# A change to a kernel

A Trainium2 kernel in raw Bass. Each change is traced through the code before it is run; then its result is given, and at the end why.

## The inputs

The reference program's inputs, by name, type and shape:

~~~text
x: float32 [2, 1024, 256]
ctx_1024: float32 [2, 77, 256]
g_xattn: float32 [1]
g_ffn: float32 [1]
L0_xattn_Wq: float32 [256, 256]
L0_xattn_bq: float32 [256]
L0_xattn_Wk: float32 [256, 256]
L0_xattn_bk: float32 [256]
L0_xattn_Wv: float32 [256, 256]
L0_xattn_bv: float32 [256]
L0_ffn_gamma: float32 [256]
L0_ffn_beta: float32 [256]
L0_ffn_router_w: float32 [8, 256]
L0_ffn_W1: float32 [8, 256, 1024]
L0_ffn_W2: float32 [8, 1024, 256]
~~~

## The kernel

This version passes the check below. Parts that the changes do not touch are left out, as marked.

~~~python
from contextlib import ExitStack
import concourse.bass as bass
from concourse import mybir
ALU = mybir.AluOpType
ACT = mybir.ActivationFunctionType
AX = mybir.AxisListType
F32, F16, BF16, I32 = mybir.dt.float32, mybir.dt.float16, mybir.dt.bfloat16, mybir.dt.int32
P = 128
B, S, D = 2, 1024, 256
C = 77
KD = D // P
NT = B * S // P
G = 4
NG = NT // G
E, H = 8, 1024
HC = H // P
CX = C + E
TOP = 2
PAIRS = TOP * NT
GAP = 3
TILES = max(GAP * k + min((TOP * B * S + (E - k) * (P - 1)) // P, (E - k) * B * S // P) for k in range(E))
EPS = 1e-5
TEMP = 1.5
BETA = 1.0 / D ** 0.5
FILL = [[0], [1], [2], [], [3]]
ROUTING_UPPER = [4, 5]
LATE_LOWER = [[4], [5], [], [6], [7], [], [8], [9], [], [10], [11], [], [12], [13], [], [14], [15]]
LATE_UPPER = [[n for n in ns if n not in ROUTING_UPPER] for ns in LATE_LOWER]
W_SCALE, X_SCALE, H_SCALE = 64.0, 16.0, 16.0
CHUNK = KD * H
NW = 2 * E
AHEAD = 3
PEELED = len(LATE_LOWER)
WARM = [20, 8, 4, 4, 8, 12, 4]
UNUSED = TOP * B * S
SURE = 37
BODY = 6
def gated_attention_moe(nc, x, ctx, g_x, g_f, wq, bq, wk, bk, wv, bv, gamma, beta, router, w1, w2, out):
    with ExitStack() as stack:
        def sb(name, shape, dt=F32):
            return stack.enter_context(nc.sbuf_tensor(name, shape, dt))
        def sem(name):
            return stack.enter_context(nc.semaphore(name))
        u_rows = nc.dram_tensor("u_rows", [B * S, D], F32, kind="Internal").ap()
        z_rows = nc.dram_tensor("z_rows", [B * S + GAP * P, D], F32, kind="Internal").ap()
        w_rows = nc.dram_tensor("w_rows", [UNUSED + GAP * P, 1], F32, kind="Internal").ap()
        ps = stack.enter_context(nc.psum_tensor("ps", [P, 8, 512], F32))
        w = sb("w", [P, AHEAD * CHUNK + NW * 2 * CHUNK], F16)
        w_hi, w_lo = w[:, 0:NW * 2 * CHUNK], w[:, AHEAD * CHUNK:]
        def raw(n):
            return w_lo[:, n * 2 * CHUNK:(n + 1) * 2 * CHUNK].bitcast(F32)
        def half(which, n):
            return which[:, n * 2 * CHUNK:n * 2 * CHUNK + CHUNK]
        never_loaded = w[:, CHUNK:2 * CHUNK].bitcast(F32)
        setup = sb("setup", [P, 3072])
        xs = sb("xs", [P, NT, D])
        arena = sb("arena", [P, 7168])
        def view(start, cols, dt=F32):
            return arena[:, start:start + cols].bitcast(dt) if dt != F32 else arena[:, start:start + cols]
        xT = view(1024, KD * 512).rearrange("p (k t) -> p k t", k=KD)
        ub = view(3072, 2 * G * D).rearrange("p (n i d) -> p n i d", n=2, i=G)
        pr = view(5120, 2 * G * C).rearrange("p (n i c) -> p n i c", n=2, i=G)
        pT = view(5760, 512)
        wq_sb = setup[:, 0:512].rearrange("p (k n) -> p k n", k=KD)
        wk_sb = setup[:, 512:1024].rearrange("p (k n) -> p k n", k=KD)
        wv_sb = setup[:, 1024:1536].rearrange("p (k n) -> p k n", k=KD)
        wqT = setup[:, 1536:2048].rearrange("p (m d) -> p m d", m=KD)
        xn = [ap.rearrange("p (i d) -> p i d", i=G) for ap in (view(0, G * D), setup[:, 0:G * D])]
        ctxT = setup[:, 2048:2048 + KD * B * C].rearrange("p (k c) -> p k c", k=KD)
        kT = setup[:, 2368:2368 + KD * B * C].rearrange("p (k c) -> p k c", k=KD)
        ctx_sb = never_loaded[:, 0:512].rearrange("p (b d) -> p b d", b=B)
        rows = never_loaded[:, 512:768]
        at_tile = view(0, PAIRS * TILES // 2, BF16).rearrange("p (k t a) -> p k t a", k=TOP, t=NT)
        coded = view(800, PAIRS * 2 * TILES // 2, BF16).rearrange("p (k t c a) -> p k t c a", k=TOP, t=NT, c=2)
        at_lane = view(2400, PAIRS * P // 2, BF16).rearrange("p (n b) -> p n b", n=PAIRS)
        tot = view(4448, E * NT).rearrange("p (e t) -> p e t", e=E)
        cum = view(4576, E * NT).rearrange("p (e t) -> p e t", e=E)
        pos = view(4704, NT * E).rearrange("p (t e) -> p t e", e=E)
        picked = view(4832, PAIRS * E).rearrange("p (k t e) -> p k t e", k=TOP, t=NT)
        ecmp = view(5088, TILES * E)[0:1].rearrange("p (a e) -> p a e", a=TILES)
        slot = view(5488, 3 * PAIRS).rearrange("p (n c) -> p n c", n=3)
        slot_i = view(5584, 3 * PAIRS, I32).rearrange("p (n c) -> p n c", n=3)
        code = view(5680, 2 * TILES).rearrange("p (n c) -> p n c", n=2)
        dstf = view(5780, 2 * TILES).rearrange("p (n c) -> p n c", n=2)
        etab_f = view(5880, TILES)[0:1]
        slot_i2 = view(5930, TILES, I32)
        tile_no = view(6800, TILES)
        unused_row = view(6850, -(-TILES // GAP) * GAP)
        latest_no = view(6904, -(-TILES // GAP) * GAP)
        zeros = view(7112, GAP)
        pair, src, dst = view(6960, TILES, I32), view(7010, TILES, I32), view(7060, TILES, I32)
        ug = view(0, 3 * D).rearrange("p (s d) -> p s d", s=3)
# ... lines 93 to 99 left out
        ident = sb("ident", [P, P])
        before = sb("before", [P, P], BF16)
        ones_b = sb("ones_b", [P, P], BF16)
        ones_f = sb("ones_f", [P, P])
        lane_no = sb("lane_no", [P, P], BF16)
        choice_lane = sb("choice_lane", [P, TOP])
        expert_no = sb("expert_no", [P, G, E])
# ... lines 107 to 123 left out
        def score_bank(g):
            return ps[:, 2 + 4 * (g % 2), 0:G * CX].rearrange("p (i c) -> p i c", i=G)
        lg_x = sb("lg_x", [P, 2, G, E])
        gb16 = sb("gb16", [P, KD, 2])
        stats = sb("stats", [P, G, 6])
        mv = sb("mv", [P, 2, 2, G, 2])
        var1 = sb("var1", [P, 2, G])
        rstd1 = sb("rstd1", [P, 2, G])
        var2 = sb("var2", [P, 2, NG, G])
        rstd2 = sb("rstd2", [P, 2, NG, G])
        less_mean = sb("less_mean", [P, NG, G])
        u_bias = sb("u_bias", [P, NG, G])
        res_scale = sb("res_scale", [P, 3, NG, G])
        x_bias = res_scale[:, 0, 0:2]
        small = sb("small", [P, 4, G])
        lg = sb("lg", [P, G, E])
        top = sb("top", [P, NT, E])
        top_no = sb("top_no", [P, NT, E], mybir.dt.uint32)
        sel = sb("sel", [P, TOP, NT, E])
        sel_sum = sb("sel_sum", [P, NT * E], BF16)
        edge = sb("edge", [P, E + 1])
        ecnt = sb("ecnt", [P, 4, E])
        ecnt_i = sb("ecnt_i", [P, 2, E], I32)
        slot_w = sb("slot_w", [P, 3])
        etab = sb("etab", [1, TILES + 1], I32)
        smx = sb("smx", [P, 2, NT])
        wts = sb("wts", [P, TOP, NT])
        x_in = [sem(f"x_in{g}") for g in range(NG)]
        rows_in, wq_in, wk_in, wv_in, vectors_in = (sem(n) for n in ("rows_in", "wq_in", "wk_in", "wv_in", "vectors_in"))
        x_biased = sem("x_biased")
        w_in = [sem(f"w_in{n}") for n in range(NW)]
        const_made, const_chain, edge_made, pad_written = (
            sem(n) for n in ("const_made", "const_chain", "edge_made", "pad_written"))
        w_hi_made, w_lo_made = sem("w_hi_made"), sem("w_lo_made")
        setup_pe, setup_copied, vectors_made = sem("setup_pe"), sem("setup_copied"), sem("vectors_made")
        ident_made, gates_made = sem("ident_made"), sem("gates_made")
        stats1, pow1, xn_made = sem("stats1"), sem("pow1"), sem("xn_made")
        x_turned, xT_made = sem("x_turned"), sem("xT_made")
        scored, centred, exped = sem("scored"), sem("centred"), sem("exped")
        p_turned, pT_made, attended = sem("p_turned"), sem("pT_made"), sem("attended")
        x2_made, stats2, pow_chain, pow2, pow3, u_made = (sem(n) for n in ("x2_made", "stats2", "pow_chain", "pow2", "pow3", "u_made"))
        warm_made, res_coded = sem("warm_made"), sem("res_coded")
        u_written = [sem(f"u_written{g}") for g in range(NG)]
        rg_summed, rg_centred, u_logits_read = sem("rg_summed"), sem("rg_centred"), sem("u_logits_read")
        logits_done, ranked = sem("logits_done"), sem("ranked")
        counted, coded_made, coded_out, index_made = (sem(n) for n in ("counted", "coded_made", "coded_out", "index_made"))
        res_made = sem("res_made")
        w_centred, w_exped = sem("w_centred"), sem("w_exped")
        at_tile_made, lanes_made, etab_made, codes_made = (
            sem(n) for n in ("at_tile_made", "lanes_made", "etab_made", "codes_made"))
        dve_step = sem("dve_step")
        gathered = [sem(f"gathered{s}") for s in range(3)]
        scattered = [sem(f"scattered{s}") for s in range(3)]
        uT_ready, xf_made, xh_made, x_ready = sem("uT_ready"), sem("xf_made"), sem("xh_made"), sem("x_ready")
        h_ready, silu_done = sem("h_ready"), sem("silu_done")
        hh_made, split_done = sem("hh_made"), sem("split_done")
        y_ready, y_out = sem("y_ready"), sem("y_out")
        z_written, weights_made, w_written, dst_made, all_added, out_written = (
            sem(n) for n in ("z_written", "weights_made", "w_written", "dst_made", "all_added", "out_written"))
        weighed = [sem(f"weighed{s}") for s in range(3)]
        w1_in = [sem(f"w1_in{b}") for b in range(2)]
        N_ROWS, N_VECTORS = 6, 3
        N_CONST = 11
        x_view = x.rearrange("b (p i) d -> b p i d", p=P)
        u_view = u_rows.rearrange("(p t) d -> p t d", p=P)
        def group(ap, g):
            return ap[g // 2, :, G * (g % 2):G * (g % 2) + G, :]
        def weight_source(n):
            e = n // 2
            if n % 2 == 0:
                return w1[e].rearrange("(k p) n -> p k n", p=P)
            return w2[e].rearrange("(c p) n -> p c n", p=P)
        def run_tiles(eng, engine, step, finish, more=None):
            for j in range(SURE):
                step(j, j % BODY, j // 3)
            eng.wait_ge(etab_made, 1)
            with eng.If(tiles_used(engine) > SURE):
                if more:
                    more()
                for j in range(SURE, TILES):
                    step(j, j % BODY, j // 3)
                finish(TILES)
            with eng.Else():
                finish(SURE)
        def tiles_used(engine):
            return nc.values_load(etab[0:1, TILES:TILES + 1], engines=(engine,), min_val=0, max_val=TILES,
                                  skip_runtime_bounds_check_because="a count of tiles, which the shapes bound")
        def late(which, j):
            return which[j] if isinstance(j, int) and j < PEELED else []
        block = stack.enter_context(nc.Block())
        @block.sync
        def _(sp):
            def load_x(g):
                sp.dma_start(xs[:, G * g:G * g + G, :], group(x_view, g)).then_inc(x_in[g], 16)
# ... lines 218 to 220 left out
            load_x(1)
            for g in range(2, NG):
                load_x(g)
            def load_weights(n):
                shape = "p (k n) -> p k n"
                sp.dma_start(raw(n).rearrange(shape, k=KD if n % 2 == 0 else HC), weight_source(n)).then_inc(w_in[n], 16)
# ... lines 227 to 234 left out
        def _(pool):
# ... lines 236 to 239 left out
            pool.memset(vectors[:], 0.0).then_inc(vectors_made, 1)
            pool.memset(ones_b[:], 1.0).then_inc(warm_made, 1)
            pool.wait_ge(vectors_made, 1)
            pool.dma_start(bv_sb[0:1], bv.unsqueeze(0)).then_inc(vectors_in, 16)
            pool.dma_start(g_sb[0:1, 0:1], g_x.unsqueeze(0)).then_inc(vectors_in, 16)
            pool.dma_start(g_sb[0:1, 1:2], g_f.unsqueeze(0)).then_inc(vectors_in, 16)
            pool.memset(expo[:], -0.5).then_inc(const_made, 1)
            pool.memset(ones_f[:], 1.0).then_inc(const_made, 1)
            pool.wait_ge(const_made, 1)
            def power_x(g):
                pool.wait_ge(stats1, g + 1)
                pool.tensor_tensor(rstd1[:, g % 2], var1[:, g % 2], expo[:], ALU.pow).then_inc(pow1, 1)
                if g >= 2:
                    pool.wait_ge(pow1, g + 1)
                    pool.tensor_tensor(x_bias[:, g % 2], x_bias[:, g % 2], rstd1[:, g % 2], ALU.mult).then_inc(x_biased, 1)
            def power_x2(g):
                pool.wait_ge(stats2, g + 1)
                pool.tensor_tensor(rstd2[:, 0, g], var2[:, 0, g], expo[:], ALU.pow).then_inc(pow_chain, 1)
                pool.wait_ge(pow_chain, g + 1)
                pool.tensor_tensor(u_bias[:, g], less_mean[:, g], rstd2[:, 0, g], ALU.mult).then_inc(pow2, 1)
                pool.tensor_tensor(rstd2[:, 1, g], var2[:, 1, g], expo[:], ALU.pow).then_inc(pow3, 1)
            power_x(0)
            power_x(1)
            pool.memset(edge[:, 0:1], 0.0).then_inc(edge_made, 1)
            pool.memset(zeros, 0.0).then_inc(edge_made, 1)
            pool.wait_ge(edge_made, 2)
            pool.dma_start(w_rows[UNUSED:UNUSED + GAP * P].rearrange("(p i) o -> p (i o)", p=P),
                           zeros).then_inc(pad_written, 16)
            pool.memset(before[:], 1.0).then_inc(const_chain, 1)
            pool.wait_ge(const_chain, 2)
            pool.affine_select(out=before[:], in_=before[:], compare_op=ALU.is_gt, fill=0.0, base=0,
                               pattern=[[1, P]], channel_multiplier=-1).then_inc(const_made, 1)
            def numbers(ap, pattern, base, channel):
                pool.iota(ap, pattern=pattern, base=base, channel_multiplier=channel,
                          allow_small_or_imprecise_dtypes=True).then_inc(const_made, 1)
            numbers(lane_no[:], [[1, P]], 0, 0)
            numbers(tile_no, [[1, TILES]], 0, 0)
            numbers(latest_no, [[1, -(-TILES // GAP)], [0, GAP]], 0, 0)
            numbers(first_no[:], [[GAP, E]], 0, 0)
            numbers(choice_lane[:], [[P, TOP]], 1, 1)
            numbers(ttile_no[:], [[1, NT]], 0, 0)
            numbers(expert_no[:], [[0, G], [1, E]], 0, 0)
            numbers(unused_row, [[0, -(-TILES // GAP)], [P, GAP]], UNUSED + NT, 1)
            for t in range(NG):
                if t + 2 < NG:
                    power_x(t + 2)
                power_x2(t)
            for k in range(TOP):
                pool.wait_ge(at_tile_made, k + 1)
                pool.tensor_tensor(coded[:, k, :, 1], at_tile[:, k],
                                   ttile_no[:].unsqueeze(2).to_broadcast([P, NT, TILES]), ALU.mult).then_inc(codes_made, 1)
            def gather(j):
                col = min(j, TILES - 1)
                pool.indirect_dma_start(out=ug[:, j % 3], out_offset=None, in_=u_rows,
                                        in_offset=bass.IndirectOffsetOnAxis(ap=src[:, col:col + 1], axis=0)
                                        ).then_inc(gathered[j % 3], 16)
            for g in range(NG):
                pool.wait_ge(u_written[g], 16)
            pool.wait_ge(index_made, 1)
            for j in range(3):
                gather(j)
            def weigh(j):
                pool.indirect_dma_start(out=slot_w[:, j % 3:j % 3 + 1], out_offset=None, in_=w_rows,
                                        in_offset=bass.IndirectOffsetOnAxis(ap=pair[:, j:j + 1], axis=0)
                                        ).then_inc(weighed[j % 3], 16)
# ... lines 305 to 312 left out
            def add_rows(j):
                pool.wait_ge(y_out, j + 1)
                for i in range(GAP) if j == GAP else range(j - 1, j) if j > GAP else ():
                    pool.wait_ge(scattered[i % 3], 16 * (i // 3 + 1))
                pool.indirect_dma_start(out=z_rows, out_offset=bass.IndirectOffsetOnAxis(ap=dst[:, j:j + 1], axis=0),
                                        in_=ys[:, j % 3], in_offset=None, compute_op=ALU.add).then_inc(scattered[j % 3], 16)
            def rows_of(j):
                pool.wait_ge(uT_ready, j - 2)
                gather(j)
# ... lines 322 to 340 left out
            with pool.Else():
                pool.wait_ge(scattered[(SURE - 1) % 3], 16 * ((SURE - 1) // 3 + 1))
                for j in range(SURE, SURE + 2):
                    pool.wait_ge(gathered[j % 3], 16 * (j // 3 + 1))
            pool.memset(edge[:, E:E + 1], 0.0).then_inc(all_added, 1)
        @block.scalar
        def _(act):
            def upper(n):
                act.wait_ge(w_in[n], 16)
                if n >= 2:
                    act.wait_ge(w_lo_made, n - 1)
                act.activation(half(w_hi, n), raw(n), ACT.Copy, scale=W_SCALE).then_inc(w_hi_made, 1)
            def copy(to, of):
                act.activation(to, of, ACT.Copy).then_inc(setup_copied, 1)
            def turned_x(g):
                act.wait_ge(x_turned, g + 1)
                for k in range(KD):
                    act.activation(xT[:, k], ps[:, k], ACT.Copy).then_inc(xT_made, 1)
            def load_rows(to, of):
                act.dma_start(to, of).then_inc(rows_in, 16)
# ... lines 361 to 370 left out
            for k in range(KD):
                act.activation(rg[:, k], cols[:, k, 4:12], ACT.Copy, scale=cols[:, k, 2:3]).then_inc(setup_copied, 1)
            act.wait_ge(setup_pe, 2)
            copy(wqT, ps[:, 4].rearrange("p (m d) -> p m d", m=KD))
            act.wait_ge(setup_pe, 3)
            for m in range(KD):
                act.activation(kT[:, m], ps[:, 5, m * B * C:(m + 1) * B * C], ACT.Identity,
                               bias=cols[:, m, 1:2]).then_inc(setup_copied, 1)
            turned_x(0)
            act.wait_ge(setup_pe, 4)
# ... lines 381 to 384 left out
            copy(r_bias[:], ps[:, 7, 200:208])
            act.activation(gb16[:], cols[:, :, 2:4], ACT.Copy, scale=X_SCALE).then_inc(setup_copied, 1)
            def norm_x(g):
                act.wait_ge(x_biased, g - 1)
                act.wait_ge(x_turned, g - 1)
                for i in range(G):
                    ins = act.activation(xn[g % 2][:, i], xs[:, G * g + i], ACT.Identity, bias=x_bias[:, g % 2, i:i + 1],
                                         scale=rstd1[:, g % 2, i:i + 1])
                ins.then_inc(xn_made, 1)
            def norm_u(g):
                act.wait_ge(pow2, g + 1)
                if g >= 2:
                    act.wait_ge(u_written[g - 2], 16)
                for i in range(G):
                    ins = act.activation(ub[:, g % 2, i], xs[:, G * g + i], ACT.Identity, bias=u_bias[:, g, i:i + 1],
                                         scale=rstd2[:, 0, g, i:i + 1])
                ins.then_inc(u_made, 1)
            def store_u(g):
                act.wait_ge(u_made, g + 1)
                act.dma_start(u_view[:, G * g:G * g + G, :], ub[:, g % 2]).then_inc(u_written[g], 16)
            def exponentials(g):
                act.wait_ge(centred, g + 1)
                for i in range(G):
                    ins = act.activation(pr[:, g % 2, i], score_bank(g)[:, i, 0:C], ACT.Exp, scale=BETA,
                                         bias=small[:, 0, i:i + 1], accum_out=den[:, g % 2, i:i + 1])
                ins.then_inc(exped, 1)
            exponentials(0)
# ... lines 412 to 415 left out
            copy(vT, ps[:, 4, 0:KD * B * C].rearrange("p (k b c) -> p k b c", k=KD, b=B))
            for t in range(NG):
                if t + 1 < NG:
                    turned_x(t + 1)
                if t == 0:
# ... lines 421 to 426 left out
                if t >= 1:
                    norm_u(t - 1)
                    store_u(t - 1)
                if t + 1 < NG:
                    exponentials(t + 1)
                if t + 2 < NG:
                    norm_x(t + 2)
            for n in FILL[NG]:
                upper(n)
            norm_u(NG - 1)
            store_u(NG - 1)
            act.wait_ge(res_coded, 1)
            for t in range(NT):
                act.activation(xs[:, t], xs[:, t], ACT.Identity, bias=res_scale[:, 2, t // G, t % G:t % G + 1],
                               scale=res_scale[:, 1, t // G, t % G:t % G + 1]).then_inc(res_made, 1)
            act.wait_ge(res_made, NT)
            act.dma_start(z_rows[0:B * S].rearrange("(p t) d -> p t d", p=P), xs[:]).then_inc(z_written, 16)
            act.dma_start(z_rows[B * S:B * S + GAP * P].rearrange("(p t) d -> p t d", p=P), xs[:, 0:GAP]).then_inc(z_written, 16)
            for k in range(TOP):
                act.wait_ge(at_tile_made, k + 1)
                act.activation(coded[:, k, :, 0], at_tile[:, k], ACT.Copy, scale=choice_lane[:, k:k + 1]).then_inc(lanes_made, 1)
            for n in ROUTING_UPPER:
                upper(n)
            act.wait_ge(w_centred, 1)
            act.activation(top[:], top[:], ACT.Exp, scale=1.0 / TEMP).then_inc(w_exped, 1)
            def place(j):
                return nc.values_load(etab[0:1, bass.ds(j, 1)] if not isinstance(j, int) else etab[0:1, j:j + 1],
                                      engines=(mybir.EngineType.Activation,), min_val=0, max_val=(E - 1) * 4 * CHUNK,
                                      skip_runtime_bounds_check_because="the table's entries are clamped to the experts")
            def fetch(j, b):
                if isinstance(j, int):
                    act.wait_ge(w_lo_made, 2 * min(j // GAP, E - 1) + 1)
                at = place(j)
                act.dma_start(w1_here[:, b, 0], w_hi[:, bass.ds(at, CHUNK)]).then_inc(w1_in[b], 16)
                act.dma_start(w1_here[:, b, 1], w_lo[:, bass.ds(at, CHUNK)]).then_inc(w1_in[b], 16)
            def step(j, phase, turn):
                s = phase % 3
                for half in range(2):
# ... lines 465 to 467 left out
                    act.activation(ps[:, 2 + half], ps[:, half], ACT.Silu,
                                   scale=1.0 / (W_SCALE * X_SCALE)).then_inc(silu_done, 1)
                for half in range(2):
                    act.wait_ge(silu_done, j * 2 + (half + 1))
                    if not isinstance(j, int) or j > 2:
                        act.wait_ge(y_ready, j - 2)
                    act.activation(hh[:, s, 512 * half:512 * half + 512], ps[:, 2 + half], ACT.Copy,
                                   scale=H_SCALE).then_inc(hh_made, 1)
                if GAP - 2 <= j < SURE - 2 or SURE <= j < TILES - 2:
                    fetch(j + 2, phase % 2)
                for n in late(LATE_UPPER, j + 1):
                    upper(n)
            act.activation(small[:, 0, 0:1], edge[:, 0:1], ACT.Silu)
            act.wait_ge(weights_made, 1)
            act.dma_start(w_rows[0:UNUSED].rearrange("(k p t) o -> p k (t o)", k=TOP, p=P), wts[:]).then_inc(w_written, 16)
            act.wait_ge(etab_made, 1)
            act.wait_ge(z_written, 32)
            def finish(n):
                pass
            def more():
                for j in (SURE, SURE + 1):
                    fetch(j, j % 2)
            run_tiles(act, mybir.EngineType.Activation, step, finish, more)
        @block.vector
        def _(dve):
            steps = [0]
            def link(ins):
                steps[0] += 1
                ins.then_inc(dve_step, 1)
                dve.wait_ge(dve_step, steps[0])
            def lower(n):
                dve.wait_ge(w_hi_made, n + 1)
                dve.scalar_tensor_tensor(out=half(w_lo, n), in0=raw(n), scalar=W_SCALE, in1=half(w_hi, n),
                                         op0=ALU.mult, op1=ALU.subtract).then_inc(w_lo_made, 1)
            def moments(g, which):
                for i in range(G):
                    ins = dve.bn_stats(stats[:, i], xs[:, G * g + i])
                link(ins)
                for i in range(G):
                    ins = dve.bn_aggr(mv[:, which, g % 2, i], stats[:, i])
                link(ins)
            def variance_x(g):
                dve.wait_ge(x_in[g], 16)
                moments(g, 0)
                dve.tensor_scalar(x_bias[:, g % 2], mv[:, 0, g % 2, :, 0], -1.0, None, ALU.mult)
                dve.tensor_scalar(var1[:, g % 2], mv[:, 0, g % 2, :, 1], EPS, None, ALU.add).then_inc(stats1, 1)
            def spread_x(g):
                dve.wait_ge(pow1, g + 1)
                link(dve.tensor_tensor(sd1[:, g % 2], var1[:, g % 2], rstd1[:, g % 2], ALU.mult))
            def norm_x(g):
                if g == 1:
                    dve.wait_ge(setup_pe, 3)
                dve.wait_ge(pow1, g + 1)
                for i in range(G):
                    ins = dve.tensor_scalar(xn[g % 2][:, i], xs[:, G * g + i], mv[:, 0, g % 2, i, 0:1],
                                            rstd1[:, g % 2, i:i + 1], ALU.subtract, ALU.mult)
                ins.then_inc(xn_made, 1)
            def centre(g):
                dve.wait_ge(scored, g + 1)
                scores = score_bank(g)
                if g >= 2:
                    spread_x(g)
                link(dve.tensor_reduce(small[:, 1], scores[:, :, 0:C], AX.X, ALU.max))
                link(dve.tensor_tensor(lg_x[:, g % 2], scores[:, :, C:CX], sd1[:, g % 2].unsqueeze(2).to_broadcast([P, G, E]),
                                       ALU.mult))
                dve.tensor_scalar(small[:, 0], small[:, 1], -BETA, None, ALU.mult).then_inc(centred, 1)
            def attend(g):
                dve.wait_ge(exped, g + 1)
# ... lines 536 to 549 left out
                dve.tensor_scalar(less_mean[:, g], mean, -1.0, None, ALU.mult)
                dve.tensor_scalar(var2[:, 1, g], var, EPS, None, ALU.add).then_inc(stats2, 1)
                dve.wait_ge(logits_done, g + 1)
                dve.tensor_tensor(lg[:], ps[:, 7, 0:G * E].rearrange("p (i e) -> p i e", i=G),
                                  small[:, 3].unsqueeze(2).to_broadcast([P, G, E]), ALU.mult).then_inc(u_logits_read, 1)
            def logits(g):
                dve.wait_ge(u_logits_read, g + 1)
                link(dve.tensor_tensor(lg[:], lg[:], lg_x[:, g % 2], ALU.add))
                dve.wait_ge(pow2, g + 1)
                link(dve.tensor_tensor(lg[:], lg[:], rstd2[:, 0, g].unsqueeze(2).to_broadcast([P, G, E]), ALU.mult))
                link(dve.tensor_tensor(lg[:], lg[:], r_bias[:].unsqueeze(1).to_broadcast([P, G, E]), ALU.add))
            def choose(g):
# ... lines 562 to 568 left out
                for k in range(TOP):
                    ins = dve.tensor_tensor(sel[:, k, own], expert_no[:],
                                            top_no[:, own, k:k + 1].to_broadcast([P, G, E]), ALU.is_equal)
                link(ins)
                dve.tensor_tensor(sel_sum[:, G * E * g:G * E * (g + 1)].rearrange("p (i e) -> p i e", i=G),
                                  sel[:, 0, own], sel[:, 1, own], ALU.add).then_inc(ranked, 1)
            variance_x(0)
            variance_x(1)
# ... lines 577 to 581 left out
            for b in range(B):
                ins = dve.scalar_tensor_tensor(out=gk[:, :, b, C:CX], in0=ps[:, 2, 0:E].unsqueeze(1).to_broadcast([P, KD, E]),
                                               scalar=-1.0 / D, in1=rg[:], op0=ALU.mult, op1=ALU.add)
            ins.then_inc(rg_centred, 1)
            variance_x(2)
            centre(0)
            for t in range(NG):
                if t == 1:
                    variance_x(3)
# ... lines 591 to 593 left out
                if t >= 1:
                    logits(t - 1)
                    choose(t - 1)
                if t + 1 < NG:
                    centre(t + 1)
                attend(t)
            dve.wait_ge(pow3, NG)
            link(dve.tensor_scalar(res_scale[:, 0], rstd2[:, 1], tg[:, 1:2], None, ALU.mult))
            dve.tensor_scalar(res_scale[:, 1], res_scale[:, 0], 1.0, None, ALU.add)
            dve.tensor_tensor(res_scale[:, 2], res_scale[:, 0], less_mean[:], ALU.mult).then_inc(res_coded, 1)
            for n in FILL[NG]:
                lower(n)
            logits(NG - 1)
            choose(NG - 1)
            for g in (NG - 2, NG - 1):
                dve.wait_ge(u_written[g], 16)
            dve.wait_ge(counted, 1)
            link(dve.tensor_copy(tot, ps[:, 7, NT * E:2 * NT * E].rearrange("p (t e) -> p e t", e=E)))
            flat = "p e t -> p (e t)"
            link(dve.tensor_tensor_scan(cum.rearrange(flat), ones_f[:], tot.rearrange(flat), 0.0, ALU.mult, ALU.add))
            link(dve.tensor_copy(edge[:, 1:E + 1], cum[:, :, NT - 1]))
            link(dve.tensor_tensor(ecnt[:, 0], edge[:, 1:E + 1], edge[:, 0:E], ALU.subtract))
            link(dve.tensor_scalar(ecnt_i[:, 0], ecnt[:, 0], float(P - 1), None, ALU.add))
            link(dve.tensor_scalar(ecnt_i[:, 1], ecnt_i[:, 0], 7, None, ALU.arith_shift_right))
            link(dve.tensor_copy(ecnt[:, 1], ecnt_i[:, 1]))
            link(dve.tensor_tensor_scan(ecnt[:, 2], first_no[:], ecnt[:, 1], 0.0, ALU.max, ALU.add))
            link(dve.tensor_tensor(ecnt[:, 3], ecnt[:, 2], ecnt[:, 1], ALU.subtract))
            link(dve.scalar_tensor_tensor(out=ecnt[:, 3], in0=ecnt[:, 3], scalar=float(P), in1=edge[:, 0:E],
                                          op0=ALU.mult, op1=ALU.subtract))
            link(dve.tensor_tensor(cum, cum, tot, ALU.subtract))
            link(dve.tensor_tensor(cum, cum, ecnt[:, 3].unsqueeze(2).to_broadcast([P, E, NT]), ALU.add))
            link(dve.tensor_tensor(pos, ps[:, 7, 0:NT * E].rearrange("p (t e) -> p t e", e=E),
                                   cum.rearrange("p e t -> p t e"), ALU.add))
            for k in range(TOP):
                ins = dve.tensor_tensor(picked[:, k], sel[:, k], pos, ALU.mult)
            link(ins)
            link(dve.tensor_reduce(slot[:, 0], picked.rearrange("p k t e -> p (k t) e"), AX.X, ALU.add))
            link(dve.tensor_copy(slot_i[:, 0], slot[:, 0]))
            dve.tensor_scalar(slot_i[:, 1], slot_i[:, 0], 7, None, ALU.arith_shift_right)
            link(dve.tensor_scalar(slot_i[:, 2], slot_i[:, 0], P - 1, None, ALU.bitwise_and))
            link(dve.tensor_copy(slot[:, 1:3], slot_i[:, 1:3]))
            tile_of = slot[:, 1].rearrange("p (k t) -> p k t", k=TOP)
            for k in range(TOP):
                ins = dve.tensor_tensor(at_tile[:, k], tile_no.unsqueeze(1).to_broadcast([P, NT, TILES]),
                                        tile_of[:, k].unsqueeze(2).to_broadcast([P, NT, TILES]), ALU.is_equal)
                ins.then_inc(at_tile_made, 1)
            for n in range(PAIRS):
                ins = dve.tensor_scalar(at_lane[:, n], lane_no[:], slot[:, 2, n:n + 1], None, ALU.is_equal)
                if n % 8 == 7:
                    ins.then_inc(coded_made, 1)
            dve.wait_ge(coded_out, 1)
            link(dve.tensor_copy(code.rearrange("p c a -> p (c a)"), ps[:, 7, 256:256 + 2 * TILES]))
            dve.scalar_tensor_tensor(out=dstf[:, 0], in0=code[:, 0], scalar=0.0, in1=unused_row[:, 0:TILES], op0=ALU.is_equal, op1=ALU.mult)
            link(dve.scalar_tensor_tensor(out=dstf[:, 1], in0=code[:, 0], scalar=float(NT), in1=code[:, 1],
                                          op0=ALU.mult, op1=ALU.add))
            link(dve.scalar_tensor_tensor(out=pair, in0=dstf[:, 1], scalar=float(-NT), in1=dstf[:, 0],
                                          op0=ALU.add, op1=ALU.add))
            dve.tensor_scalar(src, pair, B * S - 1, None, ALU.bitwise_and).then_inc(index_made, 1)
            link(dve.tensor_scalar(slot_i2, pair, 12, 11, ALU.arith_shift_right, ALU.arith_shift_left))
            dve.wait_ge(index_made, 1)
            dve.tensor_tensor(dst, src, slot_i2, ALU.add).then_inc(dst_made, 1)
            dve.tensor_tensor(ecmp, tile_no[0:1].unsqueeze(2).to_broadcast([1, TILES, E]),
                              ecnt[0:1, 2].unsqueeze(1).to_broadcast([1, TILES, E]), ALU.is_ge).then_inc(dve_step, 1)
            steps[0] += 1
            dve.wait_ge(dve_step, steps[0])
            link(dve.tensor_reduce(etab_f, ecmp, AX.X, ALU.add))
            dve.tensor_copy(etab[:, TILES:TILES + 1], ecnt[0:1, 2, E - 1:E])
            link(dve.scalar_tensor_tensor(out=etab_f, in0=etab_f, scalar=float(E - 1), in1=latest_no[0:1, 0:TILES],
                                          op0=ALU.min, op1=ALU.min))
            dve.tensor_scalar(etab[:, 0:TILES], etab_f, float(4 * CHUNK), None, ALU.mult).then_inc(etab_made, 1)
            link(dve.tensor_copy(smx[:, 0], top[:, :, 0]))
            dve.tensor_tensor(top[:], top[:], smx[:, 0].unsqueeze(2).to_broadcast([P, NT, E]), ALU.subtract).then_inc(w_centred, 1)
            dve.wait_ge(w_exped, 1)
            link(dve.tensor_reduce(smx[:, 1], top[:], AX.X, ALU.add))
            link(dve.reciprocal(smx[:, 0], smx[:, 1]))
            link(dve.tensor_scalar(smx[:, 1], smx[:, 0], tg[:, 1:2], 1.0 / (W_SCALE * H_SCALE), ALU.mult, ALU.mult))
            for k in range(TOP):
                ins = dve.tensor_tensor(wts[:, k], top[:, :, k], smx[:, 1], ALU.mult)
            ins.then_inc(weights_made, 1)
            def prepare(j, s):
                dve.wait_ge(uT_ready, j + 1)
                for k in range(KD):
                    ins = dve.tensor_scalar(xf[:, k], ps[:, 6, k * P:(k + 1) * P], gb16[:, k, 0:1], gb16[:, k, 1:2],
                                            ALU.mult, ALU.add)
                ins.then_inc(xf_made, 1)
                dve.wait_ge(xf_made, j + 1)
                dve.tensor_copy(xh[:, s], xf).then_inc(xh_made, 1)
                dve.wait_ge(xh_made, j + 1)
                dve.tensor_tensor(xl[:, s], xf, xh[:, s], ALU.subtract).then_inc(x_ready, 1)
            def evacuate(j, s, turn):
                dve.wait_ge(y_ready, j + 1)
                if not isinstance(turn, int) or turn > 0:
                    dve.wait_ge(scattered[s], turn * 16)
                dve.wait_ge(weighed[s], turn * 16 + 16)
                dve.tensor_scalar(ys[:, s], ps[:, 7, 0:D], slot_w[:, s:s + 1], None, ALU.mult).then_inc(y_out, 1)
            def lower_hidden(j, s):
                for half in range(2):
                    part = slice(512 * half, 512 * half + 512)
                    dve.wait_ge(hh_made, j * 2 + (half + 1))
                    dve.scalar_tensor_tensor(out=hl[:, s, part], in0=ps[:, 2 + half], scalar=H_SCALE, in1=hh[:, s, part],
                                             op0=ALU.mult, op1=ALU.subtract).then_inc(split_done, 1)
            def step(j, phase, turn):
                s = phase % 3
                if not isinstance(j, int) or j > 1:
                    evacuate(j - 2, (s + 1) % 3, turn - (s < 2))
                prepare(j + 1, (s + 1) % 3)
                for n in late(LATE_LOWER, j)[:1]:
                    lower(n)
                lower_hidden(j, s)
                for n in late(LATE_LOWER, j)[1:]:
                    lower(n)
            prepare(0, 0)
            def finish(n):
                evacuate(n - 2, (n - 2) % 3, (n - 2) // 3)
                evacuate(n - 1, (n - 1) % 3, (n - 1) // 3)
            run_tiles(dve, mybir.EngineType.DVE, step, finish)
        @block.tensor
        def _(pe):
            def keep_warm(times, bank):
                for _ in range(times):
                    pe.matmul(ps[:, bank].rearrange("p (n q) -> p n q", n=4), ones_b[:],
                              ones_b[:].unsqueeze(1).to_broadcast([P, 4, P]), start=True, stop=True)
# ... lines 716 to 743 left out
            def turn_x(g):
                pe.wait_ge(xn_made, g + 1)
                for i in range(G):
                    for k in range(KD):
                        ins = pe.transpose(ps[:, k, i * P:(i + 1) * P], xn[g % 2][:, i, k * P:(k + 1) * P], ident[:])
                ins.then_inc(x_turned, 1)
# ... lines 750 to 762 left out
            def turn_p(g):
                pe.wait_ge(exped, g + 1)
                for i in range(G):
                    ins = pe.transpose(ps[0:C, 3, i * P:(i + 1) * P], pr[:, g % 2, i], ident[:])
                ins.then_inc(p_turned, 1)
            def attend(g):
                pe.wait_ge(pT_made, g + 1)
                if g >= 1:
                    pe.wait_ge(x2_made, g)
                for i in range(G):
                    ins = pe.matmul(ps[:, 4 + i // 2, D * (i % 2):D * (i % 2) + D], pT[0:C, i * P:(i + 1) * P],
                                    v_sb[0:C, (g // 2) * D:(g // 2 + 1) * D], start=True, stop=True)
                ins.then_inc(attended, 1)
            def turn_v():
                for k in range(KD):
                    for b in range(B):
                        n = (k * B + b) * C
                        ins = pe.transpose(ps[:, 4, n:n + C], v_sb[0:C, b * D + k * P:b * D + (k + 1) * P], ident[0:C, 0:C])
                ins.then_inc(setup_pe, 1)
            def route_v():
                pe.wait_ge(setup_copied, 14)
                for b in range(B):
                    for k in range(KD):
                        ins = pe.matmul(ps[0:C, 7, 320 + b * E:320 + (b + 1) * E], vT[:, k, b], rgc[:, k],
                                        start=(k == 0), stop=(k == KD - 1))
                ins.then_inc(setup_pe, 1)
            def route(g):
                if g >= 1:
                    pe.wait_ge(u_logits_read, g)
                for i in range(G):
                    ins = pe.matmul(ps[:, 7, i * E:(i + 1) * E], pT[0:C, i * P:(i + 1) * P], vr[0:C, g // 2], start=True, stop=True)
                ins.then_inc(logits_done, 1)
            keep_warm(WARM[1], 0)
# ... lines 796 to 801 left out
            for m in range(KD):
                pe.matmul(ps[:, 7, 200:200 + E], cols[:, m, 3:4].to_broadcast([P, P]), cols[:, m, 4:12],
                          start=(m == 0), stop=(m == KD - 1))
            for m in range(KD):
# ... lines 806 to 812 left out
            for b in range(B):
                for k in range(KD):
                    pe.matmul(ps[0:C, 3, b * D:(b + 1) * D], ctxT[:, k, b * C:(b + 1) * C], wv_sb[:, k],
                              start=(k == 0), stop=False)
                pe.matmul(ps[0:C, 3, b * D:(b + 1) * D], ones_f[:, 0:C], bv_sb, start=False, stop=True)
            pe.matmul(ps[:, 5, 400:402], ones_f[:], g_sb, start=True, stop=True).then_inc(setup_pe, 1)
            pe.wait_ge(setup_copied, 13)
            pe.wait_ge(gates_made, 1)
            turn_v()
            for t in range(NG):
                if t + 1 < NG:
                    keep_warm(WARM[2], 0)
                    turn_x(t + 1)
                if t == 0:
                    route_v()
                turn_p(t)
                if t + 1 < NG:
                    score(t + 1)
                attend(t)
                if t == 0:
                    pe.wait_ge(setup_copied, 15)
                route(t)
            keep_warm(WARM[4], 0)
            pe.wait_ge(ranked, NG)
            pe.matmul(ps[:, 7, 0:NT * E], before[:], sel_sum[:], start=True, stop=True)
            pe.matmul(ps[:, 7, NT * E:2 * NT * E], ones_b[:], sel_sum[:], start=True, stop=True).then_inc(counted, 1)
            for n in range(PAIRS):
                if n % 8 == 0:
                    pe.wait_ge(coded_made, n // 8 + 1)
                if n % NT == 0:
                    pe.wait_ge(codes_made, n // NT + 1)
                    pe.wait_ge(lanes_made, n // NT + 1)
                ins = pe.matmul(ps[:, 7, 256:256 + 2 * TILES], at_lane[:, n],
                                coded[:, n // NT, n % NT].rearrange("p c a -> p (c a)"),
                                start=(n == 0), stop=(n == PAIRS - 1))
            ins.then_inc(coded_out, 1)
            def turn_rows(j, s, turn):
                pe.wait_ge(gathered[s], (turn + 1) * 16)
                if not isinstance(j, int) or j > 0:
                    pe.wait_ge(x_ready, j)
                for k in range(KD):
                    ins = pe.transpose(ps[:, 6, k * P:(k + 1) * P], ug[:, s, k * P:(k + 1) * P], ident[:])
                ins.then_inc(uT_ready, 1)
            def hidden(j, s, b):
# ... lines 857 to 862 left out
                for c in range(HC):
# ... lines 864 to 866 left out
                    for k in range(KD):
                        part = slice(k * H + c * P, k * H + (c + 1) * P)
                        pe.matmul(o, hi[:, part], xh[:, s, k], start=(k == 0), stop=False)
                        pe.matmul(o, hi[:, part], xl[:, s, k], start=False, stop=False)
                        ins = pe.matmul(o, lo[:, part], xh[:, s, k], start=False, stop=(k == KD - 1))
                    if c % 4 == 3:
                        ins.then_inc(h_ready, 1)
            def back(j, s, at):
                pe.wait_ge(split_done, j * 2 + 2)
                if j_of(j) is not None:
                    pe.wait_ge(w_lo_made, 2 * min(j // GAP, E - 1) + 2)
                if not isinstance(j, int) or j > 0:
                    pe.wait_ge(y_out, j)
                o = ps[:, 7, 0:D]
                for c in range(HC):
                    part = bass.ds(at + (2 * CHUNK + c * D), D)
                    hi, lo = hh[:, s, c * P:(c + 1) * P], hl[:, s, c * P:(c + 1) * P]
                    pe.matmul(o, hi, w_hi[:, part], start=(c == 0), stop=False)
                    pe.matmul(o, hi, w_lo[:, part], start=False, stop=False)
                    ins = pe.matmul(o, lo, w_hi[:, part], start=False, stop=(c == HC - 1))
                ins.then_inc(y_ready, 1)
            def j_of(j):
                return j if isinstance(j, int) else None
            def place(j):
                return nc.values_load(etab[0:1, bass.ds(j, 1)] if not isinstance(j, int) else etab[0:1, j:j + 1],
                                      engines=(mybir.EngineType.PE,), min_val=0, max_val=(E - 1) * 4 * CHUNK,
                                      skip_runtime_bounds_check_because="the table's entries are clamped to the experts")
            known = {}
            def step(j, phase, turn):
                s = phase % 3
                turn_rows(j + 1, (s + 1) % 3, turn + (s == 2))
                at = place(j)
                hidden(j, s, phase % 2)
                if j_of(j) != 0:
                    back(j - 1, (s + 2) % 3, known["last"])
                known["last"] = at
# ... lines 903 to 906 left out
            def finish(n):
                back(n - 1, (n - 1) % 3, place(n - 1))
            run_tiles(pe, mybir.EngineType.PE, step, finish)
_INS = ["x", "ctx_1024", "g_xattn", "g_ffn", "L0_xattn_Wq", "L0_xattn_bq", "L0_xattn_Wk", "L0_xattn_bk",
        "L0_xattn_Wv", "L0_xattn_bv", "L0_ffn_gamma", "L0_ffn_beta", "L0_ffn_router_w", "L0_ffn_W1", "L0_ffn_W2"]
def kernel(**inputs):
# ... lines 913 to 918 left out
    for name in _INS:
        a = _np.ascontiguousarray(inputs[name])
        arrays[f"in_{name}"] = a
        args.append(nc.dram_tensor(f"in_{name}", a.shape, _mybir.dt.from_np(a.dtype), kind="ExternalInput").ap())
    out = nc.dram_tensor("out_0", (B, S, D), F32, kind="ExternalOutput").ap()
# ... lines 924 to 927 left out
~~~

## The check

Each version is built for the chip and then run in the instruction-level simulator with its race detector on. The run must end, and the outputs must be finite and agree with the reference within bounds. A version can fail by a data race, a semaphore race, a deadlock, NaN or inf, wrong values, a read of memory that it has not written, or a refusal by the build. The simulator fills memory that was never written with NaN and refuses most reads of bytes that still belong to an earlier tile.

## Change 1, to the kernel above

~~~diff
--- before.py
+++ after.py
@@ -18,6 +18,7 @@
 TOP = 2
 PAIRS = TOP * NT
 GAP = 3
+ACT_LANES = 8
 TILES = max(GAP * k + min((TOP * B * S + (E - k) * (P - 1)) // P, (E - k) * B * S // P) for k in range(E))
 EPS = 1e-5
 TEMP = 1.5
@@ -73,8 +74,7 @@
         at_tile = view(0, PAIRS * TILES // 2, BF16).rearrange("p (k t a) -> p k t a", k=TOP, t=NT)
         coded = view(800, PAIRS * 2 * TILES // 2, BF16).rearrange("p (k t c a) -> p k t c a", k=TOP, t=NT, c=2)
         at_lane = view(2400, PAIRS * P // 2, BF16).rearrange("p (n b) -> p n b", n=PAIRS)
-        tot = view(4448, E * NT).rearrange("p (e t) -> p e t", e=E)
-        cum = view(4576, E * NT).rearrange("p (e t) -> p e t", e=E)
+        lane_off = view(6100, ACT_LANES * P // 2, BF16).rearrange("p (n b) -> p n b", n=ACT_LANES)
         pos = view(4704, NT * E).rearrange("p (t e) -> p t e", e=E)
         picked = view(4832, PAIRS * E).rearrange("p (k t e) -> p k t e", k=TOP, t=NT)
         ecmp = view(5088, TILES * E)[0:1].rearrange("p (a e) -> p a e", a=TILES)
@@ -140,6 +140,7 @@
         top = sb("top", [P, NT, E])
         top_no = sb("top_no", [P, NT, E], mybir.dt.uint32)
         sel = sb("sel", [P, TOP, NT, E])
+        none = sb("none", [P, E], BF16)
         sel_sum = sb("sel_sum", [P, NT * E], BF16)
         edge = sb("edge", [P, E + 1])
         ecnt = sb("ecnt", [P, 4, E])
@@ -169,6 +170,8 @@
         counted, coded_made, coded_out, index_made = (sem(n) for n in ("counted", "coded_made", "coded_out", "index_made"))
         res_made = sem("res_made")
         w_centred, w_exped = sem("w_centred"), sem("w_exped")
+        none_made = sem("none_made")
+        lanes_off, act_lanes = sem("lanes_off"), sem("act_lanes")
         at_tile_made, lanes_made, etab_made, codes_made = (
             sem(n) for n in ("at_tile_made", "lanes_made", "etab_made", "codes_made"))
         dve_step = sem("dve_step")
@@ -261,6 +264,7 @@
             power_x(0)
             power_x(1)
             pool.memset(edge[:, 0:1], 0.0).then_inc(edge_made, 1)
+            pool.memset(none[:], 0.0).then_inc(none_made, 1)
             pool.memset(zeros, 0.0).then_inc(edge_made, 1)
             pool.wait_ge(edge_made, 2)
             pool.dma_start(w_rows[UNUSED:UNUSED + GAP * P].rearrange("(p i) o -> p (i o)", p=P),
@@ -445,6 +449,12 @@
             for k in range(TOP):
                 act.wait_ge(at_tile_made, k + 1)
                 act.activation(coded[:, k, :, 0], at_tile[:, k], ACT.Copy, scale=choice_lane[:, k:k + 1]).then_inc(lanes_made, 1)
+            for n in range(PAIRS - ACT_LANES, PAIRS):
+                act.activation(lane_off[:, n - PAIRS + ACT_LANES], lane_no[:], ACT.Abs, scale=-1.0,
+                               bias=slot[:, 2, n:n + 1]).then_inc(lanes_off, 1)
+            act.wait_ge(lanes_off, ACT_LANES)
+            act.activation(at_lane[:, PAIRS - ACT_LANES:PAIRS], lane_off, ACT.Relu, scale=-1.0,
+                           bias=ones_f[:, 0:1]).then_inc(act_lanes, 1)
             for n in ROUTING_UPPER:
                 upper(n)
             act.wait_ge(w_centred, 1)
@@ -608,22 +618,14 @@
             for g in (NG - 2, NG - 1):
                 dve.wait_ge(u_written[g], 16)
             dve.wait_ge(counted, 1)
-            link(dve.tensor_copy(tot, ps[:, 7, NT * E:2 * NT * E].rearrange("p (t e) -> p e t", e=E)))
-            flat = "p e t -> p (e t)"
-            link(dve.tensor_tensor_scan(cum.rearrange(flat), ones_f[:], tot.rearrange(flat), 0.0, ALU.mult, ALU.add))
-            link(dve.tensor_copy(edge[:, 1:E + 1], cum[:, :, NT - 1]))
-            link(dve.tensor_tensor(ecnt[:, 0], edge[:, 1:E + 1], edge[:, 0:E], ALU.subtract))
-            link(dve.tensor_scalar(ecnt_i[:, 0], ecnt[:, 0], float(P - 1), None, ALU.add))
+            link(dve.tensor_scalar(ecnt_i[:, 0], ps[:, 7, NT * E:NT * E + E], float(P - 1), None, ALU.add))
             link(dve.tensor_scalar(ecnt_i[:, 1], ecnt_i[:, 0], 7, None, ALU.arith_shift_right))
             link(dve.tensor_copy(ecnt[:, 1], ecnt_i[:, 1]))
             link(dve.tensor_tensor_scan(ecnt[:, 2], first_no[:], ecnt[:, 1], 0.0, ALU.max, ALU.add))
             link(dve.tensor_tensor(ecnt[:, 3], ecnt[:, 2], ecnt[:, 1], ALU.subtract))
-            link(dve.scalar_tensor_tensor(out=ecnt[:, 3], in0=ecnt[:, 3], scalar=float(P), in1=edge[:, 0:E],
-                                          op0=ALU.mult, op1=ALU.subtract))
-            link(dve.tensor_tensor(cum, cum, tot, ALU.subtract))
-            link(dve.tensor_tensor(cum, cum, ecnt[:, 3].unsqueeze(2).to_broadcast([P, E, NT]), ALU.add))
-            link(dve.tensor_tensor(pos, ps[:, 7, 0:NT * E].rearrange("p (t e) -> p t e", e=E),
-                                   cum.rearrange("p e t -> p t e"), ALU.add))
+            link(dve.scalar_tensor_tensor(out=pos, in0=ecnt[:, 3].unsqueeze(1).to_broadcast([P, NT, E]), scalar=float(P),
+                                          in1=ps[:, 7, 0:NT * E].rearrange("p (t e) -> p t e", e=E),
+                                          op0=ALU.mult, op1=ALU.add))
             for k in range(TOP):
                 ins = dve.tensor_tensor(picked[:, k], sel[:, k], pos, ALU.mult)
             link(ins)
@@ -637,7 +639,7 @@
                 ins = dve.tensor_tensor(at_tile[:, k], tile_no.unsqueeze(1).to_broadcast([P, NT, TILES]),
                                         tile_of[:, k].unsqueeze(2).to_broadcast([P, NT, TILES]), ALU.is_equal)
                 ins.then_inc(at_tile_made, 1)
-            for n in range(PAIRS):
+            for n in range(PAIRS - ACT_LANES):
                 ins = dve.tensor_scalar(at_lane[:, n], lane_no[:], slot[:, 2, n:n + 1], None, ALU.is_equal)
                 if n % 8 == 7:
                     ins.then_inc(coded_made, 1)
@@ -833,11 +835,30 @@
                     pe.wait_ge(setup_copied, 15)
                 route(t)
             keep_warm(WARM[4], 0)
+            def count(t):
+                later = NT - t
+                ins = pe.matmul(ps[:, 7, (t + 1) * E:(NT + 1) * E].rearrange("p (t e) -> p t e", e=E), ones_b[:],
+                                sel_sum[:, t * E:(t + 1) * E].unsqueeze(1).to_broadcast([P, later, E]),
+                                start=False, stop=(t == NT - 1))
+                return ins
+            def rank(t, n):
+                pe.matmul(ps[:, 7, t * E:(t + n) * E], before[:], sel_sum[:, t * E:(t + n) * E], start=False, stop=False)
+            pe.wait_ge(ranked, NG - 1)
+            pe.wait_ge(none_made, 1)
+            pe.matmul(ps[:, 7, 0:(NT + 1) * E].rearrange("p (t e) -> p t e", e=E), ones_b[:],
+                      none[:].unsqueeze(1).to_broadcast([P, NT + 1, E]), start=True, stop=False)
+            rank(0, G * (NG - 1))
+            for t in range(G * (NG - 1)):
+                count(t)
             pe.wait_ge(ranked, NG)
-            pe.matmul(ps[:, 7, 0:NT * E], before[:], sel_sum[:], start=True, stop=True)
-            pe.matmul(ps[:, 7, NT * E:2 * NT * E], ones_b[:], sel_sum[:], start=True, stop=True).then_inc(counted, 1)
+            rank(G * (NG - 1), G)
+            for t in range(G * (NG - 1), NT):
+                ins = count(t)
+            ins.then_inc(counted, 1)
             for n in range(PAIRS):
-                if n % 8 == 0:
+                if n == PAIRS - ACT_LANES:
+                    pe.wait_ge(act_lanes, 1)
+                elif n % 8 == 0:
                     pe.wait_ge(coded_made, n // 8 + 1)
                 if n % NT == 0:
                     pe.wait_ge(codes_made, n // NT + 1)
~~~

### Trace

1. Hunks in order.
 - `ACT_LANES = 8` is new.
 - `tot` and `cum` go; `lane_off` takes arena columns 6100 to 6612 as BF16.
 - `none`, a [P, 8] BF16 buffer, is new.
 - Semaphores `none_made`, `lanes_off`, `act_lanes` are new.
 - Pool gains a memset of `none`.
 - ScalarE gains eight Abs passes into `lane_off` and one Relu into the last eight slices of `at_lane`.
 - VectorE loses the copy, scan and differences on `tot`/`cum`/`edge`; it reads PSUM bank 7 directly for totals and `pos`.
 - VectorE's lane loop runs 24 times, not 32.
 - TensorE replaces two count matmuls in bank 7 by one zero matmul, two `rank` and sixteen `count` matmuls, the first of them after `ranked >= NG - 1`.
 - TensorE's wait at n = 24 becomes `act_lanes`.

2. Sizes. NT = 2048/128 = 16, NG = 4, PAIRS = 32. TILES: k=0 gives 39, k=4 gives 12+35 = 47, k=5 gives 15+34 = 49, k=6 gives 18+32 = 50, k=7 gives 21+16 = 37. So TILES = 50.

3. `lane_off` at 6100..6612. `pT = view(5760, 512)` covers 5760..6272 and overlaps. Can the Abs passes land while TensorE still reads `pT`? ScalarE first waits `at_tile_made` 2, which VectorE raises after `dve.wait_ge(counted, 1)`, which TensorE raises on a matmul after `route(3)`. Matmuls complete in program order, so the overlap is ordered. `slot_i2` ends at 5980 and `tile_no` starts at 6800; lines 93 to 99 are left out, so other views there are not known.

4. Abs and Relu operands. `bias=slot[:, 2, n:n + 1]` is written by `link(dve.tensor_copy(slot[:, 1:3], ...))` before `at_tile_made`. `lane_no` comes from Pool's iota, issued before `power_x2(0)`. Pool's elementwise work on each core goes in order, and VectorE waits `pow2`; an explicit `const_made` wait on VectorE, if any, is in a left-out line. For n = 24 the slice is n - 32 + 8 = 0; for n = 31 it is 7. The values are |slot - lane|, at most 127, exact in BF16. Relu(1 - d) gives 1 at d = 0 and 0 otherwise, the same as `is_equal`. `act.wait_ge(lanes_off, 8)` covers the read-after-write on ScalarE. The result goes to at_lane[24:32], which VectorE no longer writes.

5. TensorE's coded loop. Waits fall at n = 0 (`coded_made` 1), 8 (2), 16 (3), 24 (`act_lanes` 1). VectorE raises `coded_made` at n = 7, 15, 23: three times. The counts match. ScalarE reaches `act_lanes` without needing `coded_out`, so no cycle arises.

6. Arithmetic of the counts. `count(t)` writes columns (t+1)*8 to 136. For t = 0: later = 16, 128 columns; t = 8: later = 8, 64 columns from 72; t = 15: later = 1, columns 128..136. Column block 16 therefore holds the total of each expert, and block t holds the sum of blocks before t, plus `before` ranks from `rank`. `ps[:, 7, NT * E:NT * E + E]` is 128..136: totals. The old `pos` was the rank within the tile, plus the exclusive count of earlier tiles, plus 128 times the expert's first tile; the new one is the same sum. The values agree.

7. Accumulation flags. The zero matmul has start=True over 0..136 and clears the bank's bits, then writes 0 and sets the bits; later ones accumulate. Nothing else in bank 7 accumulates between, and the coded matmul at 256 starts after VectorE's reads through `coded_made`. In `pos`, in0 is SBUF and only in1 is PSUM, which is legal. `none` is written by Pool and awaited by `none_made`.

8. Removed `edge[:, 1:E + 1]` writes: column E is still memset by Pool at the end, and ScalarE reads only column 0. No reader of columns 1..7 remains in the printed lines.

9. The moved wait. Formerly `pe.wait_ge(ranked, NG)` stood before any count matmul. Now `pe.wait_ge(ranked, NG - 1)`, that is 3, stands before
`pe.matmul(ps[:, 7, 0:(NT + 1) * E]..., start=True, stop=False)`.
Who else uses columns 0..136 of bank 7? `route(g)` writes `ps[:, 7, i * E:(i + 1) * E]`, columns 0..32, and raises `logits_done`. VectorE's `attend(g)` reads them: `dve.tensor_tensor(lg[:], ps[:, 7, 0:G * E]...).then_inc(u_logits_read, 1)`.

10. Run VectorE's loop. t = 0: centre(1), attend(0). t = 1: logits(0), choose(0) → `ranked` 1, centre(2), attend(1). t = 2: choose(1) → `ranked` 2, centre(3), attend(2). t = 3: logits(2), choose(2) → `ranked` 3, then attend(3), which waits `logits_done` 4 and only then reads columns 0..32. choose(3) → `ranked` 4 comes after the loop, behind `logits(NG - 1)`, which waits `u_logits_read` 4.

11. Run TensorE. At t = 3 `route(3)` waits `u_logits_read` 3, writes columns 0..32 and raises `logits_done` 4. Then come `keep_warm(WARM[4], 0)` (eight matmuls in bank 0), `ranked >= 3` and `none_made >= 1`, then the zero matmul. Does `ranked` 3 imply that attend(3)'s read is done? No: it is raised by choose(2), ahead of attend(3) in VectorE's stream. Does another wait of TensorE imply it? `u_logits_read` is awaited to at most 3 in `route`; `x2_made` at most 3 in `attend(3)`; the printed lines between `route(3)` and the zero matmul are complete and hold none. The next wait that would cover it, `ranked` NG, stands after the zero matmul, `rank(0, 12)` and twelve `count` matmuls.

12. Is the read likely to be late in time too? VectorE's attend(3) reaches the logits read after the variance operations (part of its body is left out), while TensorE has only eight warm matmuls in between. So the overwrite may come first, leaving zeros and partial counts in place of group 3's logits, which would change the routing. In either timing the accesses are unordered: a TensorE write and a VectorE read in the same bank and quadrants. The Trainium skill's page on PSUM says that such simultaneous access is not arbitrated and raises an error, so software must guard by semaphore.

13. The remaining read by `rank(0, 12)` and the first `count`s takes `sel_sum` columns 0..96, covered by `ranked` 3; columns 96..128 are covered by `ranked` 4. Those close.

14. Weighing. The lane split, the algebra and the buffers hold. The one fault is the early start of the count group in bank 7, whose columns 0..32 still hold group 3's logits awaiting VectorE. No semaphore orders the two on any schedule, so a detector should report it as a race on PSUM before the outputs are compared; wrong values are the second possible symptom. The forecast is a data race.

Verdict before the run: it fails with a data race (chance of passing: 4 in 100).

### Result

The version failed with a data race.

~~~text
PsumBankConflict: PSUM bank conflict (core 0): DVE READ(ps) and the earlier PE WRITE(ps) both use PSUM bank 7, partitions 0-31, and nothing orders them: the earlier instruction is PE instruction #221 and engine DVE is only synchronized with PE instructions through #207.
Prior Instruction I-3779 :  PE Matmult out=[dt.float32@ps_set+3616:[[4096, 128], [1, 104]]] in=[dt.bfloat16@sel_sum_set+24:[[128, 128], [0, 13], [1, 8]], dt.bfloat16@ones_b_set:[[128, 128], [1, 128]]] start_tensor_calc=False stop_tensor_calc=False tile_size=(128, 128) tile_position=(0, 0) 
Current Instruction I-2604 : DVE TensorTensor wait:S[logits_done]>=4 out=[dt.float32@lg_set:[[32, 128], [1, 32]]] in=[dt.float32@ps_set+3584:[[4096, 128], [1, 32]], dt.float32@small_set+12:[[16, 128], [1, 4], [0, 8]]] op=AluOpType.mult  update:S[u_logits_read]++1
~~~

## Trying a fix

Step 11 found it. The PE write is `count(3)`: `ps_set+3616`, 104 columns, `[0, 13]`. The DVE read at 3584 waits `logits_done` 4. Columns are disjoint, but bank 7 is shared. TensorE must await `u_logits_read` NG before the zero matmul; awaiting `ranked` NG would undo the early start.

~~~diff
--- before.py
+++ after.py
@@ -845,4 +845,5 @@
                 pe.matmul(ps[:, 7, t * E:(t + n) * E], before[:], sel_sum[:, t * E:(t + n) * E], start=False, stop=False)
             pe.wait_ge(ranked, NG - 1)
+            pe.wait_ge(u_logits_read, NG)
             pe.wait_ge(none_made, 1)
             pe.matmul(ps[:, 7, 0:(NT + 1) * E].rearrange("p (t e) -> p t e", e=E), ones_b[:],
~~~

The added wait puts `attend(3)`'s read before every count matmul. It cannot deadlock: `logits_done` 4 is raised earlier in TensorE's stream, and the count `u_logits_read` reaches is exactly 4. The first twelve counts still precede `ranked` NG. Remaining risks are faults the race hid: the group whose last `stop=True` covers only columns 128 to 136, the Abs and Relu lanes, and `lane_off` against left-out views. They look sound, so a pass is likely. Chance of passing: 86 in 100.

The patched version passed the check.

The run confirms that awaiting `u_logits_read` NG removes the conflict and uncovers no second fault in the simulator; the patched version was not run on a chip. The patch cures the fault: attend(3)'s read now precedes the zero matmul. It gives up the overlap of the early count matmuls with attend(3) up to that read, but keeps their start ahead of `ranked` NG. No run tested the change's other hunks alone.

## Why change 1 failed

The rule that decides is the message's own, by bank and partitions, which the Trainium skill's PSUM page also states: guard PSUM by bank and quadrant, not by address.

In the passing kernel `pe.wait_ge(ranked, NG)` protected the bank, because choose(3) follows logits(3), which waits for attend(3)'s read.

A chip could be harmed too: the zero matmul can erase group 3's logits before they are read, and the PSUM page says colliding reads return wrong data.

The trace in hindsight. The forecast was right. Step 11 decided it. Step 12 added the bank-and-quadrant rule, which the reported pair needs, since the two share no column. The result settles that nothing orders the read with count(3). The pass of the patched version settles, for the simulator and with the other hunks in place, the lane split, the count algebra and step 3's unseen arena views. Step 4 left an explicit `const_made` wait to left-out lines; the pass shows no fault there.

To carry over. When a wait is lowered so that an accumulation group starts earlier, list every read or write by another engine that the old wait covered in its PSUM bank and quadrants, whichever columns it touches, and find the semaphore that still orders each one.
